# A change to a kernel

A Trainium2 kernel in raw Bass. Each change is traced through the code before it is run; then its result is given, and at the end why.

## The inputs

From the reference program:

~~~python
kernel_name = 'mk_xattn_ffn_d1_seqx_r4_a5bc08'
~~~

The reference program's inputs, by name, type and shape:

~~~text
x: float32 [8, 256, 256]
ctx_1024: float32 [8, 77, 256]
mask_Bx1xSxS2_ik1: int32 [8, 1, 256, 77]
L0_xattn_Wq: float32 [256, 256]
L0_xattn_bq: float32 [256]
L0_xattn_Wk: float32 [256, 256]
L0_xattn_bk: float32 [256]
L0_xattn_Wv: float32 [256, 256]
L0_xattn_bv: float32 [256]
L0_xattn_Wo: float32 [256, 256]
L0_xattn_bo: float32 [256]
L0_ffn_w_router: float32 [16, 256]
L0_ffn_gate_up_proj: float32 [16, 256, 1024]
L0_ffn_down_proj: float32 [16, 512, 256]
L0_ffn_w_gate: float32 [512, 256]
L0_ffn_w_up: float32 [512, 256]
L0_ffn_w_down: float32 [256, 512]
~~~

## The kernel

This version passes the check below. Parts that the changes do not touch are left out, as marked.

~~~python
from contextlib import ExitStack
import concourse.bass as bass
from concourse import mybir
F32 = mybir.dt.float32
F16 = mybir.dt.float16
BF16 = mybir.dt.bfloat16
I32 = mybir.dt.int32
ALU = mybir.AluOpType
ACT = mybir.ActivationFunctionType
AX_X = mybir.AxisListType.X
P = 128
EPS = 1e-5
MASKED = -1000000000.0
VISIBLE = 3e38
S_LAG = 2
T_LAG = 4
V_LAG = 8
EARLY = 3
TS = 32
NG = 4
SETS = 2
CODES = 32
def xattn_moe(nc, x, ctxT, mask, wqkvoT, qkbias, vobias, wrT, wguT, wdT, wexp, out):
    B, S, D = x.shape
    K = ctxT.shape[3]
    DC = D // P
    QT = S // P
    T = B * S
    NTT = T // P
    H = 16
    HD = D // H
    HC = H // DC
    HU = HC // 2
    HALF = P // 2
    HG = 2 * HD
    SCALE = HD ** -0.5
    E = wexp.shape[0]
    EW = wrT.shape[2]
    FF = wdT.shape[1] * P
    FC = FF // P
    NL = SETS * NG
    TPS = -(-((T + E * (TS - 1)) // TS) // NL)
    NT = NL * TPS
    NSTEP = SETS * TPS
    TILES_E = T / (E * TS) + 0.5
    USUAL = [min(E - 1, int(l * TPS / TILES_E)) for l in range(NL)]
    UB = QT * H // HU
    UT = UB // QT
    NE = B - EARLY
    R = B - NE
    assert UB == 8 and DC == 2 and QT == 2 and E == 16 and NTT == 16 and FC == 4 and B == 8 and NSTEP == 20
    ctx = ExitStack()
    with ctx:
        def sb(name, shape, dt=F32):
            return ctx.enter_context(nc.sbuf_tensor(name, shape, dt))
        def sem(name):
            return ctx.enter_context(nc.semaphore(name))
        rows = nc.dram_tensor("rows", [T, D + 1], F32, kind="Internal").ap()
        base = nc.dram_tensor("base", [T, D], F32, kind="Internal").ap()
        ps = ctx.enter_context(nc.psum_tensor("ps", [P, 8, 512], F32))
# ... lines 61 to 80 left out
        gu_w, d_w = DC * 2 * FF, FC * D
# ... lines 82 to 85 left out
        def carve(n, parts=P):
            at = taken[0]
            taken[0] += n
            assert taken[0] <= NG * (gu_w + d_w)
            return arena[0:parts, at:at + n]
# ... lines 91 to 95 left out
        w_gu = sb("w_gu", [P, DC, 2 * FF])
        w_d = sb("w_d", [P, FC, D])
# ... lines 98 to 116 left out
        rden = [sb(f"rden{s}", [P, HU]) for s in range(UB)]
        probT = [(carve(HU * P, K) if s < 4 else spread[0:K, (s - 4) * HU * P:(s - 3) * HU * P]).rearrange("k (h n) -> k h n", h=HU) for s in range(UB)]
        attT = sb("attT", [P, DC, S])
        x1 = sb("x1", [P, NTT, D])
        bn6b = sb("bn6b", [P, QT, 6])
        mvb = sb("mvb", [P, QT, 2])
# ... lines 123 to 125 left out
        score = sb("score", [P, NTT])
        xn2T = sb("xn2T", [P, DC, T])
        top_l = sb("top_l", [P, NTT])
        pick = sb("pick", [P, NTT, E])
# ... lines 130 to 150 left out
        at_tile = sb("at_tile", [P, NTT, NT], F16)
        tile_c = sb("tile_c", [1, NL, TPS])
        tile_new = sb("tile_new", [1, NL, TPS])
        usual = sb("usual", [1, NL])
        tile_code = sb("tile_code", [1, NL, TPS])
        digit = sb("digit", [1, SETS, NG, TPS])
        step_f = sb("step_f", [1, SETS, TPS])
        step_word = sb("step_word", [1, SETS, TPS], I32)
        token = sb("token", [P, NSTEP], I32)
        gated = [sb(f"gated{s}", [P, S]) for s in range(2)]
        act_g = [sb(f"act_g{s}", [P, 512]) for s in range(2)]
        hT = [sb(f"hT{s}", [P, FC, S]) for s in range(2)]
        w_egu = [own[c][:, 0:gu_w] for c in range(NG)] + [arena[:, c * gu_w:(c + 1) * gu_w] for c in range(NG)]
        w_ed = [own[c][:, gu_w:gu_w + d_w] for c in range(NG)] + [
            arena[:, NG * gu_w + c * d_w:NG * gu_w + (c + 1) * d_w] for c in range(NG)]
        xs = [sb(f"xs{s}", [P, D + 1]) for s in range(2)]
        logitT = qT[0][:, :, :].rearrange("p c n -> p (c n)")
        xsT = qT[0][:, 0, :].rearrange("p (c n) -> p c n", c=DC)
        ys = [qT[s][:, 1, :] for s in range(2)]
        xb = [attT[:, s, :] for s in range(2)]
        act_e, h_e = act_g
        hT_e = hT[0][:, 0:2, :].rearrange("p a n -> p (a n)").rearrange("p (k n) -> p k n", k=FC)
        wk_in, wq_in, wv_in, wo_in, w_ffn_in = sem("wk_in"), sem("wq_in"), sem("wv_in"), sem("wo_in"), sem("w_ffn_in")
        bqk_in, bvo_in, k_psum = sem("bqk_in"), sem("bvo_in"), sem("k_psum")
        x_ready = [sem(f"x_ready{s}") for s in range(2)]
        ctx_ready = [sem(f"ctx_ready{s}") for s in range(2)]
        mask_ready = [sem(f"mask_ready{s}") for s in range(2)]
        const_base, const_ready, bq_ready, const_dve = sem("const_base"), sem("const_ready"), sem("bq_ready"), sem("const_dve")
        ln_step, ve_ready, rstd_ready, xn_ready = sem("ln_step"), sem("ve_ready"), sem("rstd_ready"), sem("xn_ready")
        xres_ready, seen_ready, cap_ready = sem("xres_ready"), sem("seen_ready"), sem("cap_ready")
        vz_zero, val_ready, vals_ready = sem("vz_zero"), sem("val_ready"), sem("vals_ready")
# ... lines 182 to 185 left out
        rden_ready, normalised = sem("rden_ready"), sem("normalised")
        attT_out, y_psum, x1_added = sem("attT_out"), sem("y_psum"), sem("x1_added")
        ln2_step, ve2_ready, rstd2_ready, xn2_ready = sem("ln2_step"), sem("ve2_ready"), sem("rstd2_ready"), sem("xn2_ready")
        xn2T_psum, xn2T_out, l_psum = sem("xn2T_psum"), sem("xn2T_out"), sem("l_psum")
        lT_psum, lT_out = sem("lT_psum"), sem("lT_out")
        route_step, top_ready, eneg_ready, onehot_ready = sem("route_step"), sem("top_ready"), sem("eneg_ready"), sem("onehot_ready")
        cnt_psum, places_ready, tile_e_ready = sem("cnt_psum"), sem("places_ready"), sem("tile_e_ready")
        upto_ready, seen_psum, tile_p_ready, tile_psum = sem("upto_ready"), sem("seen_psum"), sem("tile_p_ready"), sem("tile_psum")
        tok_psum, token_ready, score_stored = sem("tok_psum"), sem("token_ready"), sem("score_stored")
        rows_stored = [sem(f"rows_stored{s}") for s in range(2)]
        zero_ready, xs_zero = sem("zero_ready"), sem("xs_zero")
        gu_psum, silu_done, h_ready, d_psum, shared_added = sem("gu_psum"), sem("silu_done"), sem("h_ready"), sem("d_psum"), sem("shared_added")
        early_psum, early_tanh, early_gated, early_h, early_down, early_added = (sem(n) for n in (
            "early_psum", "early_tanh", "early_gated", "early_h", "early_down", "early_added"))
        score_ready = sem("score_ready")
        gu_in = [sem(f"gu_in{a}") for a in range(SETS)]
        d_in = [sem(f"d_in{a}") for a in range(SETS)]
        xs_in = [sem(f"xs_in{s}") for s in range(2)]
        xs_scaled, xsT_psum, xsT_out = sem("xs_scaled"), sem("xsT_psum"), sem("xsT_out")
        egate_psum, egu_psum, esilu_done, eh_ready = sem("egate_psum"), sem("egu_psum"), sem("esilu_done"), sem("eh_ready")
        ehT_psum, ehT_out, ed_psum, ys_ready = sem("ehT_psum"), sem("ehT_out"), sem("ed_psum"), sem("ys_ready")
        ys_out = [sem(f"ys_out{s}") for s in range(2)]
        xb_in = [sem(f"xb_in{s}") for s in range(2)]
        base_stored, xb_init = sem("base_stored"), sem("xb_init")
        parted = [sem(f"parted{i}") for i in range(3)]
        block = ctx.enter_context(nc.Block())
        def batches(eng, body):
            for n in range(EARLY):
                body(n // 2, n % 2, n)
            with eng.Fori(1, B // 2 - 1) as i:
                body(i, 1, None)
                body(i + 1, 0, None)
            body(B // 2 - 1, 1, B - 1)
        def unit_at(q, s, k):
            if k >= 0:
                return q, s, k
            return (q, 0, k + UB) if s else (q - 1, 1, k + UB)
        @block.sync
        def _(sp):
# ... lines 225 to 229 left out
            def load_batch(b):
                s = b % 2
                sp.dma_start(ctx_in[s][:, :, :], ctxT[b]).then_inc(ctx_ready[s], 16)
                sp.dma_start(x_in[s], x[b].rearrange("(t p) d -> p t d", p=P)).then_inc(x_ready[s], 16)
                sp.dma_start(mask_in[s][:, :, :], mask[b, 0].rearrange("(t p) k -> p t k", p=P)).then_inc(mask_ready[s], 16)
            load_batch(1)
            sp.dma_start(w_qkvo[:, 3:4], wqkvoT[:, 3:4]).then_inc(wo_in, 16)
            sp.dma_start(w_r[:, :, :], wrT).then_inc(w_ffn_in, 16)
            sp.dma_start(w_gu[:, :, :], wguT).then_inc(w_ffn_in, 16)
            sp.dma_start(w_d[:, :, :], wdT).then_inc(w_ffn_in, 16)
            def store_rows(eng, b):
                eng.wait_ge(xn2_ready, QT * (b + 1))
                eng.dma_start(rows[b * S:(b + 1) * S, 0:D].rearrange("(t p) d -> p t d", p=P),
                              xn2_now[b % 2][:, :, :]).then_inc(rows_stored[b % 2], 16)
# ... lines 244 to 252 left out
            def store_base(g):
                sp.wait_ge(early_added, g + 1)
                sp.dma_start(base[g * S:(g + 1) * S].rearrange("(t p) d -> p t d", p=P),
                             x1[:, QT * g:QT * (g + 1), :]).then_inc(base_stored, 16)
            def load_usual(a):
                for c in range(NG):
                    sp.dma_start(w_egu[a * NG + c], wexp[USUAL[a * NG + c], :, 0:gu_w]).then_inc(gu_in[a], 16)
                for c in range(NG):
                    sp.dma_start(w_ed[a * NG + c], wexp[USUAL[a * NG + c], :, gu_w:gu_w + d_w]).then_inc(d_in[a], 16)
            load_usual(0)
            for g in range(NE):
                store_base(g)
                if 1 <= g <= 3:
                    store_rows(sp, g + 2)
            store_rows(sp, B - 2)
            sp.wait_ge(y_psum, B)
            load_usual(1)
            sp.wait_ge(tile_e_ready, 1)
            def wanted(a, u):
                word = sp.value_load(step_word[0:1, a, bass.ds(u, 1)], min_val=0, max_val=CODES ** NG - 1)
                codes = [word >> (5 * c) for c in range(NG)]
                return [(sp.snap((code & (E - 1)) * (P * (gu_w + d_w))), sp.snap((code >> 4) & 1)) for code in codes]
            flat = wexp.rearrange("e p n -> (e p n)")
            def weights_of(at):
                return flat[bass.ds(at, P * (gu_w + d_w))].rearrange("(p n) -> p n", p=P)
            def load_gate_up(a, experts):
                for c, (at, new) in enumerate(experts):
                    sp.dma_start(w_egu[a * NG + c], weights_of(at)[:, 0:gu_w], cond=new).then_inc(gu_in[a], 16)
            def load_down(a, experts):
                for c, (at, new) in enumerate(experts):
                    sp.dma_start(w_ed[a * NG + c], weights_of(at)[:, gu_w:gu_w + d_w], cond=new).then_inc(d_in[a], 16)
            first = [wanted(a, 0) for a in range(SETS)]
            for a in range(SETS):
                sp.wait_ge(gu_in[a], 16 * NG)
                load_gate_up(a, first[a])
            for a in range(SETS):
                sp.wait_ge(d_in[a], 16 * NG)
                load_down(a, first[a])
            def gate_up_again(i):
                experts = wanted(i % SETS, i // SETS)
                sp.wait_ge(egu_psum, i - SETS + 1)
                load_gate_up(i % SETS, experts)
                return experts
            def down_again(i, experts):
                sp.wait_ge(ed_psum, i - SETS + 1)
                load_down(i % SETS, experts)
            now = gate_up_again(SETS)
            for i in range(SETS, NSTEP - 1):
                then = gate_up_again(i + 1)
                down_again(i, now)
                now = then
            down_again(NSTEP - 1, now)
        @block.gpsimd
        def _(pool):
            pool.memset(zeros[:, :], 0.0).then_inc(zero_ready, 1)
            for s in range(2):
                pool.memset(xs[s][:, :], 0.0).then_inc(xs_zero, 1)
            pool.memset(ident[:, :], 0.0).then_inc(const_base, 1)
            pool.memset(ones[:, :], 1.0).then_inc(const_base, 1)
            pool.memset(neghalf[:, :], -0.5).then_inc(const_ready, 1)
            pool.memset(not_before[:, :], 0.0).then_inc(const_base, 1)
            pool.wait_ge(const_base, 3)
            pool.affine_select(out=ident[:, :], in_=ident[:, :], compare_op=ALU.not_equal, fill=1.0,
# ... lines 316 to 347 left out
            def rstd_first(q, s):
                pool.wait_ge(ve_ready, 2 * q + (s + 1))
                pool.tensor_tensor(rstd[:, :], var_eps[:, :], neghalf[:, 0:QT], ALU.pow).then_inc(rstd_ready, 1)
            def rstd_second(q, s):
                pool.wait_ge(ve2_ready, 2 * q + (s + 1))
                pool.tensor_tensor(rstd2[:, :], var_eps2[:, :], neghalf[:, 0:QT], ALU.pow).then_inc(rstd2_ready, 1)
            def keep_residual(q, s):
                b = 2 * q + s
                pool.tensor_tensor(x1[:, bass.ds(QT * b, QT), :], x_in[s][:, :, :],
                                   b_vo[:, 1:2, :].to_broadcast([P, QT, D]), ALU.add).then_inc(xres_ready, 1)
            def spread_keys(q, s, c):
                b = 2 * q + s
                if c == 0:
                    pool.wait_ge(kv_out, DC * (b + 1))
                pool.tensor_tensor(kblk[s][:, c], kT[:, c:c + 1, :].to_broadcast([P, HU, K]),
                                   halfblk[:, :].rearrange("p (h o) -> p h o", o=1).to_broadcast([P, HU, K]),
                                   ALU.mult).then_inc(kblk_ready, 1)
            def place_values(q, s, n):
                b = 2 * q + s
                pool.wait_ge(val_ready, b + 1)
                if n in (0, 1):
                    pool.wait_ge(vz_zero, 2)
                else:
                    pool.wait_ge(pv_done, UB // 2 * (b - 1))
                pairs = lambda a: a.rearrange("k (p a d) -> k p a d", a=2, d=HD)
                pool.tensor_tensor(vz[s][:, :, :].rearrange("k (p a) (b d) -> k p (a b) d", a=2, b=2)[:, :, 0:4:3, :],
                                   pairs(val[:, :]), pairs(zeros[0:K, :]), ALU.add).then_inc(vals_ready, 1)
            def normalise(q, s, k):
                pool.wait_ge(rden_ready, UB * (2 * q + s) + (k + 1))
                pool.tensor_tensor(prob[k][:, :, :], prob[k][:, :, :],
                                   rden[k][:, :].rearrange("p (h o) -> p h o", o=1).to_broadcast([P, HU, K]),
                                   ALU.mult).then_inc(normalised, 1)
            def batch(q, s, n):
                nq, ns = (q + 1, 0) if s else (q, 1)
                for k in range(UB):
# ... lines 383 to 396 left out
                    if k == UB - 1:
                        place_values(nq, ns, None if n is None else n + 1)
            rstd_first(0, 0)
            for c in range(DC):
# ... lines 401 to 409 left out
            def apart(i, j):
                if j > 0:
                    pool.wait_ge(parted[i], j)
                pool.tensor_tensor(pool_carrier[:, i:i + 1], neghalf[0:1, 0:1], neghalf[0:1, 0:1], ALU.add).then_inc(parted[i], 1)
            def token_of(i):
                at = (i % SETS) * TPS + i // SETS
                return bass.IndirectOffsetOnAxis(ap=token[:, at:at + 1], axis=0)
            def gather_rows(i):
                if i >= 2:
                    pool.wait_ge(xsT_psum, i - 1)
                apart(0, i)
                pool.indirect_dma_start(xs[i % 2][:, :], None, rows, token_of(i),
                                        bounds_check=T - 1, oob_is_err=False).then_inc(xs_in[i % 2], 16)
            def gather_base(i):
                if i >= 2:
                    pool.wait_ge(ys_ready, i - 1)
                apart(1, i)
                pool.indirect_dma_start(xb[i % 2], None, base, token_of(i),
                                        bounds_check=T - 1, oob_is_err=False).then_inc(xb_in[i % 2], 16)
            def scatter_out(i):
                pool.wait_ge(ys_ready, i + 1)
                apart(2, i)
                pool.indirect_dma_start(tokens, token_of(i), ys[i % 2], None,
                                        bounds_check=T - 1, oob_is_err=False).then_inc(ys_out[i % 2], 16)
            for s in range(2):
                pool.memset(xb[s], 0.0).then_inc(xb_init, 1)
            pool.wait_ge(xb_init, 2)
            pool.wait_ge(xs_zero, 2)
            for s in range(2):
                pool.wait_ge(rows_stored[s], 16 * B // 2)
            pool.wait_ge(score_stored, 16)
            pool.wait_ge(token_ready, 1)
            for i in range(3):
                gather_rows(i)
            pool.wait_ge(base_stored, 16 * B)
            gather_base(0)
            for i in range(NSTEP + 1):
                if 3 <= i + 2 < NSTEP:
                    gather_rows(i + 2)
                if i > 0:
                    scatter_out(i - 1)
                if i + 1 < NSTEP:
                    gather_base(i + 1)
            for s in range(2):
                pool.wait_ge(ys_out[s], 16 * TPS)
        @block.tensor
        def _(pe):
            def project_k(s):
                for c in range(DC):
                    for k in range(DC):
                        mm = pe.matmul(ps[:, bank_m[0], c * K:(c + 1) * K], w_qkvo[:, 1, k, c * P:(c + 1) * P],
                                       ctx_in[s][:, k, :], start=(k == 0), stop=(k == DC - 1))
                return mm
            def project_v(s, bank, at):
                for k in range(DC):
                    mm = pe.matmul(ps[0:K, bank, at:at + D], ctx_in[s][:, k, :], w_qkvo[:, 2, k, :],
                                   start=(k == 0), stop=(k == DC - 1))
                mm.then_inc(kv_psum, 1)
            def transpose_xn(q, s):
                b = 2 * q + s
                pe.wait_ge(xn_ready, 2 * (b + 1))
                for c in range(DC):
                    for t in range(QT):
                        mm = pe.transpose(ps[:, bank_m[1], c * S + t * P:c * S + (t + 1) * P],
                                          xn[:, t, c * P:(c + 1) * P], ident[:, :])
                mm.then_inc(xnT_psum, 1)
            def project_q(q, s, bank):
                b = 2 * q + s
                if bank != bank_o:
                    pe.wait_ge(val_ready, b + 1)
                pe.wait_ge(xnT_out, b + 1)
                for c in range(DC):
                    for k in range(DC):
                        mm = pe.matmul(ps[:, bank, c * S:(c + 1) * S], w_qkvo[:, 0, k, c * P:(c + 1) * P],
                                       xnT[:, k, :], start=(k == 0), stop=(k == DC - 1))
                mm.then_inc(q_psum, 1)
# ... lines 486 to 498 left out
            def transpose_prob(q, s, k, started):
                u = UB * (2 * q + s) + k
                pe.wait_ge(normalised, u + 1)
                if started:
                    pe.wait_ge(pt_out, u - 1)
                for h in range(HU):
                    mm = pe.transpose(ps[0:K, bank_pt[k % 2], h * P:(h + 1) * P], prob[k][:, h, :], ident[:, :])
                mm.then_inc(pt_psum, 1)
# ... lines 507 to 521 left out
            def project_out(q, s, last):
                b = 2 * q + s
                pe.wait_ge(attT_out, b + 1)
                if last:
                    pe.wait_ge(x1_added, b)
                else:
                    pe.wait_ge(xnT_out, b + 3)
                for t in range(QT):
                    for k in range(DC):
                        mm = pe.matmul(ps[:, bank_m[1], t * D:(t + 1) * D], attT[:, k, t * P:(t + 1) * P], w_qkvo[:, 3, k, :],
                                       start=(k == 0), stop=(k == DC - 1))
                mm.then_inc(y_psum, 1)
            def early_transpose(g, ns):
                pe.wait_ge(xn2_ready, QT * (g + 1))
                if not isinstance(g, int) or g > 0:
                    pe.wait_ge(early_added, g)
                for c in range(DC):
                    for t in range(QT):
                        mm = pe.transpose(ps[:, bank_f, c * S + t * P:c * S + (t + 1) * P],
                                          xn2_now[ns][:, t, c * P:(c + 1) * P], ident[:, :])
                mm.then_inc(xn2T_psum, 1)
            def early_gate_up(g, m, bank):
                for part in range(2):
                    col = part * FF + m * P
                    for k in range(DC):
                        mm = pe.matmul(ps[:, bank, part * S:(part + 1) * S], w_gu[:, k, col:col + P],
                                       xn2T[:, k, bass.ds(g * S, S)], start=(k == 0), stop=(k == DC - 1))
                mm.then_inc(early_psum, 1)
            def early_down_tile(hs, t):
                for k in range(FC):
                    mm = pe.matmul(ps[:, bank_f, t * D:(t + 1) * D], hT[hs][:, k, t * P:(t + 1) * P], w_d[:, k, :],
                                   start=(k == 0), stop=(k == FC - 1))
                mm.then_inc(early_down, 1)
            def early(q, s, k, last):
# ... lines 556 to 560 left out
                if k == 3:
                    pe.wait_ge(early_h, FC * g + 1)
                    early_gate_up(g, 1, bank_f)
                if k == 4:
# ... lines 565 to 567 left out
                if k == 5:
                    pe.wait_ge(early_h, FC * g + 2)
                    early_gate_up(g, 3, bank_f)
                if k == 6:
                    pe.wait_ge(early_h, FC * g + FC)
                    early_down_tile(1 - s, 0)
            def batch(q, s, n):
# ... lines 575 to 624 left out
            def router(g):
                pe.wait_ge(xn2T_out, g + 1)
                for t in range(QT * g, QT * (g + 1)):
                    for k in range(DC):
                        mm = pe.matmul(ps[:, bank_l, t * EW:t * EW + E], xn2T[:, k, t * P:(t + 1) * P], w_r[:, k, 0:E],
                                       start=(k == 0), stop=(k == DC - 1))
                return mm
            def logits_ahead():
                pe.wait_ge(xn2T_out, B - 1)
                for k in range(DC):
                    for c in range(NG):
                        n = 2 * S if c < NG - 1 else S
                        mm = pe.matmul(ps[c * EW:(c + 1) * EW, bank_lT, 0:n], w_r[:, k, :],
                                       xn2T[:, k, 2 * S * c:2 * S * c + n], start=(k == 0), stop=(k == DC - 1))
                mm.then_inc(lT_psum, 1)
            def transpose_logits():
                pe.wait_ge(lT_out, 2)
                spots = ps[:, bank_l, :].rearrange("p (c t e) -> p t c e", c=NG, t=2 * QT)
                for t in range(2 * QT):
                    n = NG if t < QT else NG - 1
                    pe.transpose(spots[:, t, 0:n, :], logitT[0:n * EW, t * P:(t + 1) * P], ident[0:n * EW, 0:n * EW])
            def transpose_xn2(g):
                pe.wait_ge(xn2_ready, QT * (g + 1))
                for c in range(DC):
                    for t in range(QT):
                        mm = pe.transpose(ps[:, bank_x2[g - NE], c * S + t * P:c * S + (t + 1) * P],
                                          xn2_now[g % 2][:, t, c * P:(c + 1) * P], ident[:, :])
                mm.then_inc(xn2T_psum, 1)
            def gate_up(g, n, first, between=None):
                if not first:
                    pe.wait_ge(h_ready, 2 * g - 1 + n)
                for part, bank in ((0, bank_g[n]), (1, bank_u[n])):
                    for m in range(2):
                        col = part * FF + (2 * n + m) * P
                        for k in range(DC):
                            mm = pe.matmul(ps[:, bank, m * S:(m + 1) * S], w_gu[:, k, col:col + P],
                                           xn2T[:, k, bass.ds((g + NE) * S, S)], start=(k == 0), stop=(k == DC - 1))
                    mm.then_inc(gu_psum, 1)
                    if part == 0 and between is not None:
                        between()
            def down(g, s, first):
                pe.wait_ge(h_ready, 2 * (g + 1))
                if not first:
                    pe.wait_ge(shared_added, g - 1)
                for t in range(QT):
                    for k in range(FC):
                        mm = pe.matmul(ps[:, bank_d[s], t * D:(t + 1) * D], hT[s][:, k, t * P:(t + 1) * P], w_d[:, k, :],
                                       start=(k == 0), stop=(k == FC - 1))
                mm.then_inc(d_psum, 1)
            pe.wait_ge(early_added, NE)
            for k in range(UB, UB + V_LAG):
                if k % 2 == 0:
# ... lines 677 to 679 left out
                if k == UB:
                    transpose_xn2(NE)
                if k == UB + 2:
                    pe.wait_ge(s_masked, UB * B)
                    transpose_xn2(NE + 1)
            logits_ahead()
            project_out(q7, 1, True)
# ... lines 687 to 699 left out
            def find_tiles():
                pe.wait_ge(tile_p_ready, 1)
                pe.matmul(ps[0:1, bank_tok, tiles_at:tiles_at + NT], tile_p[:, :], ident[0:NT, 0:NT], start=True, stop=True).then_inc(tile_psum, 1)
            def find_tokens():
                pe.wait_ge(places_ready, 1)
                for t in range(NTT):
                    for c in range(NG):
                        mm = pe.matmul(ps[c * TS:(c + 1) * TS, bank_tok, 0:NSTEP].rearrange("p (a u) -> p a u", a=SETS), id_row[:, t, :],
                                       at_tile[:, t, :].rearrange("p (a c u) -> p c a u", a=SETS, c=NG)[:, c],
                                       start=(t == 0), stop=(t == NTT - 1))
                mm.then_inc(tok_psum, 1)
            gate_up(1, 0, False, find_tiles)
            down(0, 0, True)
            gate_up(1, 1, False, find_tokens)
            gate_up(2, 0, False)
            down(1, 1, True)
            gate_up(2, 1, False)
            def transpose_rows(i, s):
                pe.wait_ge(xs_scaled, i + 1)
                for c in range(DC):
                    mm = pe.transpose(ps[:, bank_tx, c * P:(c + 1) * P], xs[s][:, c * P:(c + 1) * P], ident[:, :])
                mm.then_inc(xsT_psum, 1)
            def expert_gate_up(i, a, u):
                pe.wait_ge(gu_in[a], 16 * NG * (u + 2))
                pe.wait_ge(xsT_out, i + 1)
                for part, bank, done in ((0, bank_eg, egate_psum), (1, bank_eu, egu_psum)):
                    for k in range(DC):
                        for c in range(NG):
                            col = k * 2 * FF + part * FF
                            mm = pe.matmul(ps[c * TS:(c + 1) * TS, bank, 0:FF], xsT[:, k, c * TS:(c + 1) * TS],
                                           w_egu[a * NG + c][:, col:col + FF], start=(k == 0), stop=(k == DC - 1))
                    mm.then_inc(done, 1)
            def transpose_hidden(i):
                pe.wait_ge(eh_ready, i + 1)
                for m in range(FC):
                    mm = pe.transpose(ps[:, bank_th, m * P:(m + 1) * P], h_e[:, m * P:(m + 1) * P], ident[:, :])
                mm.then_inc(ehT_psum, 1)
            def expert_down(i, a, u, first2):
                pe.wait_ge(d_in[a], 16 * NG * (u + 2))
                pe.wait_ge(ehT_out, i + 1)
                if not first2:
                    pe.wait_ge(ys_ready, i - 1)
                for k in range(FC):
                    for c in range(NG):
                        mm = pe.matmul(ps[c * TS:(c + 1) * TS, bank_d[a], 0:D], hT_e[:, k, c * TS:(c + 1) * TS],
                                       w_ed[a * NG + c][:, k * D:(k + 1) * D], start=(k == 0), stop=(k == FC - 1))
                mm.then_inc(ed_psum, 1)
            transpose_rows(0, 0)
            down(R - 1, (R - 1) % 2, False)
            pe.wait_ge(h_ready, 2 * R)
            expert_gate_up(0, 0, 0)
            pe.wait_ge(shared_added, R)
            transpose_rows(1, 1)
            transpose_hidden(0)
            def two_steps(m, first):
                expert_gate_up(2 * m + 1, 1, m)
                expert_down(2 * m, 0, m, first)
                transpose_rows(2 * m + 2, 0)
                transpose_hidden(2 * m + 1)
                expert_gate_up(2 * m + 2, 0, m + 1)
                expert_down(2 * m + 1, 1, m, first)
                transpose_rows(2 * m + 3, 1)
                transpose_hidden(2 * m + 2)
            two_steps(0, True)
            with pe.Fori(1, TPS - 1) as m:
                two_steps(m, False)
            last = NSTEP - 1
            expert_gate_up(last, 1, TPS - 1)
            expert_down(last - 1, 0, TPS - 1, False)
# ... lines 769 to 771 left out
        def _(act):
            def read_xnT(q, s):
                act.wait_ge(xnT_psum, 2 * q + (s + 1))
                act.activation(xnT[:, :, :].rearrange("p c n -> p (c n)"), ps[:, bank_m[1], :], ACT.Copy).then_inc(xnT_out, 1)
            def read_q(q, s, bank):
                act.wait_ge(q_psum, 2 * q + (s + 1))
                for c in range(DC):
                    act.activation(qT[s][:, c, :], ps[:, bank, c * S:(c + 1) * S], ACT.Identity,
                                   bias=bq_scaled[:, c:c + 1], scale=SCALE).then_inc(q_out, 1)
            def read_attT(q, s):
                b = 2 * q + s
                act.wait_ge(pv_done, UB // 2 * (b + 1))
                if not isinstance(b, int) or b > 0:
                    act.wait_ge(y_psum, b)
                act.activation(attT[:, :, :].rearrange("p c n -> p (c n)"), ps[:, bank_o, :], ACT.Copy).then_inc(attT_out, 1)
            def exponential(q, s, k):
                act.wait_ge(s_top, UB * (2 * q + s) + (k + 1))
                for h in range(HU):
                    ins = act.activation(prob[k][:, h, :], prob[k][:, h, :], ACT.Exp, bias=negtop[k][:, h:h + 1])
                ins.then_inc(exp_done, 1)
            def read_probT(q, s, k, started):
                b = 2 * q + s
                act.wait_ge(pt_psum, UB * b + (k + 1))
                if started:
                    act.wait_ge(pv_done, UB // 2 * (b - 1) + (k // 2 + 1))
                act.activation(probT[k][:, :, :].rearrange("p h n -> p (h n)"), ps[0:K, bank_pt[k % 2], :],
                               ACT.Copy).then_inc(pt_out, 1)
            def read_xn2T(g, bank):
                act.wait_ge(xn2T_psum, g + 1)
                act.activation(xn2T[:, :, bass.ds(g * S, S)], ps[:, bank, :].rearrange("p (c n) -> p c n", c=DC),
                               ACT.Copy).then_inc(xn2T_out, 1)
            def gate_tanh(g, m, bank):
                act.wait_ge(early_psum, FC * g + (m + 1))
                act.activation(act_g[m % 2][:, 0:S], ps[:, bank, 0:S], ACT.Tanh, scale=0.5).then_inc(early_tanh, 1)
            def batch(q, s, n):
# ... lines 807 to 810 left out
                for k in range(UB):
# ... lines 812 to 821 left out
                    if k >= T_LAG or n != 0:
                        read_probT(*unit_at(q, s, k - T_LAG), n not in (0, 1) or (n == 1 and k >= T_LAG))
                    if k == 2 and n != B - 1:
                        read_xnT(nq, ns)
# ... lines 826 to 840 left out
            for k in range(UB, UB + T_LAG):
                read_probT(B // 2 - 1, 1, k - T_LAG, True)
                if k in (UB, UB + 2):
                    g = NE + (k - UB) // 2
                    read_xn2T(g, bank_x2[g - NE])
            read_attT(B // 2 - 1, 1)
            act.wait_ge(lT_psum, 1)
            act.activation(logitT[:, 0:S], ps[:, bank_lT, 0:S], ACT.Copy).then_inc(lT_out, 1)
            act.activation(logitT[0:(NG - 1) * EW, S:2 * S], ps[0:(NG - 1) * EW, bank_lT, S:2 * S], ACT.Copy).then_inc(lT_out, 1)
            read_xn2T(B - 1, bank_x2[B - 1 - NE])
            act.wait_ge(xn2_ready, QT * B)
            act.dma_start(rows[(B - 1) * S:B * S, 0:D].rearrange("(t p) d -> p t d", p=P),
                          xn2_now[1][:, :, :]).then_inc(rows_stored[1], 16)
            act.wait_ge(top_ready, 1)
            act.activation(eneg[:, :], top_l[:, :], ACT.Exp, scale=-1.0).then_inc(eneg_ready, 1)
            def silu(g, n, started):
                act.wait_ge(gu_psum, 4 * g + 2 * n + 1)
                if started:
                    act.wait_ge(h_ready, 2 * g - 1 + n)
                act.activation(act_g[n][:, :], ps[:, bank_g[n], :], ACT.Silu).then_inc(silu_done, 1)
            silu(0, 0, False)
            act.wait_ge(score_ready, 1)
            act.dma_start(rows[:, D:D + 1].rearrange("(t p) d -> p t d", p=P),
                          score[:, :].rearrange("p (t o) -> p t o", o=1), allow_slow_non_contiguous=True).then_inc(score_stored, 16)
            def store_base(g):
                act.wait_ge(shared_added, g + 1 - NE)
                act.dma_start(base[g * S:(g + 1) * S].rearrange("(t p) d -> p t d", p=P),
                              x1[:, QT * g:QT * (g + 1), :]).then_inc(base_stored, 16)
            silu(0, 1, False)
            for g in range(1, R):
                silu(g, 0, True)
                silu(g, 1, True)
            def scale_rows(i, s, u):
                act.wait_ge(xs_in[s], 16 * (u + 1))
                act.activation(xs[s][:, 0:D], xs[s][:, 0:D], ACT.Identity, scale=xs[s][:, D:D + 1]).then_inc(xs_scaled, 1)
            def read_xsT(i):
                act.wait_ge(xsT_psum, i + 1)
                act.activation(xsT.rearrange("p c n -> p (c n)"), ps[:, bank_tx, 0:DC * P], ACT.Copy).then_inc(xsT_out, 1)
            def gate(i):
                act.wait_ge(egate_psum, i + 1)
                act.activation(act_e[:, :], ps[:, bank_eg, :], ACT.Silu).then_inc(esilu_done, 1)
            def read_hT(i):
                act.wait_ge(ehT_psum, i + 1)
                act.activation(hT_e.rearrange("p k n -> p (k n)"), ps[:, bank_th, :], ACT.Copy).then_inc(ehT_out, 1)
            scale_rows(0, 0, 0)
            read_xsT(0)
            for g in range(NE, B):
                store_base(g)
            act.wait_ge(h_ready, 2 * R)
# ... lines 890 to 893 left out
            with act.Fori(0, TPS - 1) as m:
# ... lines 895 to 901 left out
                read_hT(2 * m + 2)
            gate(NSTEP - 1)
            read_hT(NSTEP - 1)
        @block.vector
        def _(dve):
            def apart():
                dve.memset(carrier[:, :], 0.0)
            def ln1_stats(q, s):
                b = 2 * q + s
                dve.wait_ge(x_ready[s], 16 * (q + 1))
                for t in range(QT):
                    dve.bn_stats(bn6[:, t, :], x_in[s][:, t, :]).then_inc(ln_step, 1)
                dve.wait_ge(ln_step, 4 * b + 2)
                apart()
                for t in range(QT):
                    dve.bn_aggr(mv[:, t, :], bn6[:, t, :]).then_inc(ln_step, 1)
                dve.wait_ge(ln_step, 4 * b + 4)
                dve.tensor_scalar(var_eps[:, :], mv[:, :, 1], EPS, None, ALU.add).then_inc(ve_ready, 1)
            def ln1_apply(q, s, started):
                b = 2 * q + s
                dve.wait_ge(rstd_ready, b + 1)
                if started:
                    dve.wait_ge(xnT_psum, b)
                for t in range(QT):
                    dve.tensor_scalar(xn[:, t, :], x_in[s][:, t, :], mv[:, t, 0:1], rstd[:, t:t + 1],
                                      ALU.subtract, ALU.mult).then_inc(xn_ready, 1)
            def read_mask(q, s):
                b = 2 * q + s
                dve.wait_ge(mask_ready[s], 16 * (q + 1))
                dve.tensor_scalar(seen[:, :, :], mask_in[s][:, :, :], 0.0, VISIBLE, ALU.not_equal, ALU.mult).then_inc(seen_ready, 1)
                dve.wait_ge(seen_ready, b + 1)
                dve.tensor_scalar(cap[s][:, :, :], seen[:, :, :], MASKED, None, ALU.add).then_inc(cap_ready, 1)
            def read_k():
                for c in range(DC):
                    dve.tensor_scalar(kT[:, c, :], ps[:, bank_m[0], c * K:(c + 1) * K], b_qk[:, 1, c:c + 1], None,
                                      ALU.add).then_inc(kv_out, 1)
            def read_v(bank, at):
                dve.tensor_tensor(val[:, :], ps[0:K, bank, at:at + D], b_vo[0:K, 0, :], ALU.add).then_inc(val_ready, 1)
            def read_kv(q, s):
                b = 2 * q + s
                dve.wait_ge(kv_psum, b + 1)
                dve.wait_ge(kblk_ready, DC * b)
                dve.wait_ge(vals_ready, b)
                read_k()
                read_v(bank_m[0], 2 * K)
            def mask_scores(q, s, k, started):
                b = 2 * q + s
                u = UB * b + k
                t = k // UT
                if k == 0:
                    dve.wait_ge(cap_ready, b + 1)
                dve.wait_ge(s_psum, u + 1)
                if started:
                    dve.wait_ge(pt_psum, u - 7)
                dve.tensor_tensor(prob[k][:, :, :], ps[:, bank_s[k % 2], 0:HU * K].rearrange("p (h k) -> p h k", h=HU),
                                  cap[s][:, t:t + 1, :].to_broadcast([P, HU, K]), ALU.min).then_inc(s_masked, 1)
            def find_top(q, s, k):
                dve.wait_ge(s_masked, UB * (2 * q + s) + (k + 1))
                dve.tensor_reduce(negtop[k][:, :], prob[k][:, :, :], AX_X, ALU.max, negate=True).then_inc(s_top, 1)
            def sum_prob(q, s, k):
                dve.wait_ge(exp_done, UB * (2 * q + s) + (k + 1))
                dve.tensor_reduce(den[k][:, :], prob[k][:, :, :], AX_X, ALU.add).then_inc(den_ready, 1)
            def invert(q, s, k):
                dve.wait_ge(den_ready, UB * (2 * q + s) + (k + 1))
                dve.reciprocal(rden[k][:, :], den[k][:, :]).then_inc(rden_ready, 1)
            def add_attention(q, s):
# ... lines 968 to 974 left out
                for t in range(QT):
                    dve.bn_stats(bn6b[:, t, :], x1[:, bass.ds(QT * b + t, 1), :].rearrange("p o d -> p (o d)")).then_inc(ln2_step, 1)
                dve.wait_ge(ln2_step, 4 * b + 2)
                apart()
# ... lines 979 to 982 left out
            def ln2_apply(q, s):
                b = 2 * q + s
                dve.wait_ge(rstd2_ready, b + 1)
                if isinstance(b, int) and b >= NE:
                    dve.wait_ge(rows_stored[s], 16 * (b // 2))
                if isinstance(b, int) and b == B - 1:
                    dve.wait_ge(xn2T_psum, B - 2)
                for t in range(QT):
                    dve.tensor_scalar(xn2_now[s][:, t, :], x1[:, bass.ds(QT * b + t, 1), :].rearrange("p o d -> p (o d)"), mvb[:, t, 0:1],
                                      rstd2[:, t:t + 1], ALU.subtract, ALU.mult).then_inc(xn2_ready, 1)
            def early_hidden(q, s, m, bank):
                g = 2 * q + (s - EARLY)
                done = FC * g + (m + 1)
                dve.wait_ge(early_tanh, done)
                dve.scalar_tensor_tensor(gated[m % 2][:, :], act_g[m % 2][:, 0:S], 1.0, ps[:, bank, 0:S],
                                         ALU.add, ALU.mult).then_inc(early_gated, 1)
                dve.wait_ge(early_gated, done)
                dve.tensor_tensor(hT[1 - s][:, m, :], ps[:, bank, S:2 * S], gated[m % 2][:, :], ALU.mult).then_inc(early_h, 1)
            def add_early(q, s):
                g = 2 * q + (s - EARLY)
                dve.wait_ge(early_down, QT * (g + 1))
                here = x1[:, bass.ds(QT * g, QT), :]
                dve.scalar_tensor_tensor(here, ps[:, bank_f, :].rearrange("p (t d) -> p t d", t=QT), 0.5, here,
                                         ALU.mult, ALU.add).then_inc(early_added, 1)
# ... lines 1007 to 1061 left out
            def step(ins):
                ins.then_inc(route_step, 1)
                steps[0] += 1
                dve.wait_ge(route_step, steps[0])
            def over_e(ap):
                return ap.rearrange("p (t o) -> p t o", o=1).to_broadcast([P, NTT, E])
            def over_t(ap):
                return ap.rearrange("p (o e) -> p o e", o=1).to_broadcast([P, NTT, E])
# ... lines 1070 to 1084 left out
            def hidden_out(g, n, s):
                dve.wait_ge(silu_done, 2 * g + n + 1)
                dve.wait_ge(gu_psum, 4 * g + 2 * n + 2)
                dve.tensor_tensor(hT[s][:, 2 * n:2 * n + 2, :].rearrange("p m n -> p (m n)"), act_g[n][:, :],
                                  ps[:, bank_u[n], :], ALU.mult).then_inc(h_ready, 1)
            def add_shared(g, s):
                dve.wait_ge(d_psum, g + 1)
                here = x1[:, bass.ds(QT * (g + NE), QT), :]
                dve.tensor_tensor(here, ps[:, bank_d[s], :].rearrange("p (t d) -> p t d", t=QT), here, ALU.add).then_inc(shared_added, 1)
# ... lines 1094 to 1103 left out
            def by_expert(a):
                return a.rearrange("p t e -> p (t e)").rearrange("p (e t) -> p e t", e=E)
# ... lines 1106 to 1127 left out
            def one_of(a, n):
                return a.rearrange("p (t o) -> p t o", o=1).to_broadcast([P, NTT, n])
            def over_tokens(a, n):
                return a.rearrange("p (o n) -> p o n", o=1).to_broadcast([P, NTT, n])
# ... lines 1132 to 1139 left out
            dve.wait_ge(tok_psum, 1)
            dve.tensor_scalar(token[:, :], ps[:, bank_tok, 0:NSTEP], float(T), None, ALU.add).then_inc(token_ready, 1)
            hidden_out(1, 1, 1)
            for g in range(2, R):
# ... lines 1144 to 1148 left out
            def expert_hidden(i):
                dve.wait_ge(esilu_done, i + 1)
                dve.wait_ge(egu_psum, i + 1)
                dve.tensor_tensor(h_e[:, :], act_e[:, :], ps[:, bank_eu, :], ALU.mult).then_inc(eh_ready, 1)
            def expert_rows(i, a, u, first2):
                dve.wait_ge(ed_psum, i + 1)
                if not first2:
                    dve.wait_ge(ys_out[a], 16 * u)
                dve.wait_ge(xb_in[a], 16 * (u + 1))
                dve.tensor_tensor(ys[a], ps[:, bank_d[a], 0:D], xb[a], ALU.add).then_inc(ys_ready, 1)
            def two_steps(m, first):
                expert_hidden(2 * m + 1)
                expert_rows(2 * m, 0, m, first)
                expert_hidden(2 * m + 2)
                expert_rows(2 * m + 1, 1, m, first)
# ... lines 1164 to 1170 left out
_OUT = ((8, 256, 256), "float32")
def _chunked(np, w, p=128):
    *lead, r, c = w.shape
    w = w.reshape(*lead, r // p, p, c)
    return np.ascontiguousarray(np.swapaxes(w, -3, -2))
def kernel(x, ctx_1024, mask_Bx1xSxS2_ik1, L0_xattn_Wq, L0_xattn_bq, L0_xattn_Wk, L0_xattn_bk, L0_xattn_Wv,
# ... lines 1177 to 1185 left out
    experts = gate_up.shape[0]
# ... lines 1187 to 1200 left out
    for name, v in arrays.items():
        v = arrays[name] = np.ascontiguousarray(v)
        args.append(nc.dram_tensor(name, v.shape, mybir.dt.from_np(v.dtype), kind="ExternalInput").ap())
    args.append(nc.dram_tensor("out", _OUT[0], mybir.dt.from_np(np.dtype(_OUT[1])), kind="ExternalOutput").ap())
# ... lines 1205 to 1208 left out
~~~

## The check

Each version is built for the chip and then run in the instruction-level simulator with its race detector on. The run must end, and the outputs must be finite and agree with the reference within bounds. A version can fail by a data race, a semaphore race, a deadlock, NaN or inf, wrong values, a read of memory that it has not written, or a refusal by the build. The simulator fills memory that was never written with NaN and refuses most reads of bytes that still belong to an earlier tile.

## Change 1, to the kernel above

~~~diff
--- before.py
+++ after.py
@@ -163,6 +163,10 @@
         w_egu = [own[c][:, 0:gu_w] for c in range(NG)] + [arena[:, c * gu_w:(c + 1) * gu_w] for c in range(NG)]
         w_ed = [own[c][:, gu_w:gu_w + d_w] for c in range(NG)] + [
             arena[:, NG * gu_w + c * d_w:NG * gu_w + (c + 1) * d_w] for c in range(NG)]
+        more_gu, more_d = sb("more_gu", [P, gu_w]), sb("more_d", [P, d_w])
+        later_gu = [xn2T[:, 0, :], xn2T[:, 1, :], w_gu[:, :, :].rearrange("p c n -> p (c n)"), more_gu[:, :]]
+        later_d = [x1[:, 0:NTT // 4, :].rearrange("p t d -> p (t d)"), x1[:, NTT // 4:NTT // 2, :].rearrange("p t d -> p (t d)"),
+                   w_d[:, :, :].rearrange("p k d -> p (k d)"), more_d[:, :]]
         xs = [sb(f"xs{s}", [P, D + 1]) for s in range(2)]
         logitT = qT[0][:, :, :].rearrange("p c n -> p (c n)")
         xsT = qT[0][:, 0, :].rearrange("p (c n) -> p c n", c=DC)
@@ -198,6 +202,7 @@
         early_psum, early_tanh, early_gated, early_h, early_down, early_added = (sem(n) for n in (
             "early_psum", "early_tanh", "early_gated", "early_h", "early_down", "early_added"))
         score_ready = sem("score_ready")
+        later_gu_in, later_d_in = sem("later_gu_in"), sem("later_d_in")
         gu_in = [sem(f"gu_in{a}") for a in range(SETS)]
         d_in = [sem(f"d_in{a}") for a in range(SETS)]
         xs_in = [sem(f"xs_in{s}") for s in range(2)]
@@ -206,7 +211,7 @@
         ehT_psum, ehT_out, ed_psum, ys_ready = sem("ehT_psum"), sem("ehT_out"), sem("ed_psum"), sem("ys_ready")
         ys_out = [sem(f"ys_out{s}") for s in range(2)]
         xb_in = [sem(f"xb_in{s}") for s in range(2)]
-        base_stored, xb_init = sem("base_stored"), sem("xb_init")
+        base_stored, base_last, xb_init = sem("base_stored"), sem("base_last"), sem("xb_init")
         parted = [sem(f"parted{i}") for i in range(3)]
         block = ctx.enter_context(nc.Block())
         def batches(eng, body):
@@ -275,29 +280,41 @@
             flat = wexp.rearrange("e p n -> (e p n)")
             def weights_of(at):
                 return flat[bass.ds(at, P * (gu_w + d_w))].rearrange("(p n) -> p n", p=P)
-            def load_gate_up(a, experts):
+            def load_gate_up(a, experts, u):
+                homes, landed = (later_gu, later_gu_in) if a == 0 and u > 0 else (w_egu[a * NG:(a + 1) * NG], gu_in[a])
                 for c, (at, new) in enumerate(experts):
-                    sp.dma_start(w_egu[a * NG + c], weights_of(at)[:, 0:gu_w], cond=new).then_inc(gu_in[a], 16)
-            def load_down(a, experts):
+                    sp.dma_start(homes[c], weights_of(at)[:, 0:gu_w], cond=new).then_inc(landed, 16)
+            def load_down(a, experts, u):
+                homes, landed = (later_d, later_d_in) if a == 0 and u > 0 else (w_ed[a * NG:(a + 1) * NG], d_in[a])
                 for c, (at, new) in enumerate(experts):
-                    sp.dma_start(w_ed[a * NG + c], weights_of(at)[:, gu_w:gu_w + d_w], cond=new).then_inc(d_in[a], 16)
+                    sp.dma_start(homes[c], weights_of(at)[:, gu_w:gu_w + d_w], cond=new).then_inc(landed, 16)
             first = [wanted(a, 0) for a in range(SETS)]
             for a in range(SETS):
                 sp.wait_ge(gu_in[a], 16 * NG)
-                load_gate_up(a, first[a])
+                load_gate_up(a, first[a], 0)
             for a in range(SETS):
                 sp.wait_ge(d_in[a], 16 * NG)
-                load_down(a, first[a])
+                load_down(a, first[a], 0)
             def gate_up_again(i):
                 experts = wanted(i % SETS, i // SETS)
                 sp.wait_ge(egu_psum, i - SETS + 1)
-                load_gate_up(i % SETS, experts)
+                load_gate_up(i % SETS, experts, i // SETS)
                 return experts
             def down_again(i, experts):
                 sp.wait_ge(ed_psum, i - SETS + 1)
-                load_down(i % SETS, experts)
-            now = gate_up_again(SETS)
-            for i in range(SETS, NSTEP - 1):
+                load_down(i % SETS, experts, i // SETS)
+            second = [at for at, new in wanted(0, 1)]
+            for c in (NG - 1, *range(NG - 1)):
+                if c == 0:
+                    sp.wait_ge(gu_psum, 4 * R)
+                sp.dma_start(later_gu[c], weights_of(second[c])[:, 0:gu_w]).then_inc(later_gu_in, 16)
+            sp.wait_ge(base_stored, 16 * NE)
+            for c in (NG - 1, *range(NG - 1)):
+                if c == 2:
+                    sp.wait_ge(d_psum, R)
+                sp.dma_start(later_d[c], weights_of(second[c])[:, gu_w:gu_w + d_w]).then_inc(later_d_in, 16)
+            now = gate_up_again(SETS + 1)
+            for i in range(SETS + 1, NSTEP - 1):
                 then = gate_up_again(i + 1)
                 down_again(i, now)
                 now = then
@@ -441,7 +458,8 @@
             pool.wait_ge(token_ready, 1)
             for i in range(3):
                 gather_rows(i)
-            pool.wait_ge(base_stored, 16 * B)
+            pool.wait_ge(base_stored, 16 * NE)
+            pool.wait_ge(base_last, 16 * R)
             gather_base(0)
             for i in range(NSTEP + 1):
                 if 3 <= i + 2 < NSTEP:
@@ -720,14 +738,19 @@
                     mm = pe.transpose(ps[:, bank_tx, c * P:(c + 1) * P], xs[s][:, c * P:(c + 1) * P], ident[:, :])
                 mm.then_inc(xsT_psum, 1)
             def expert_gate_up(i, a, u):
-                pe.wait_ge(gu_in[a], 16 * NG * (u + 2))
+                if a == 0 and not (isinstance(u, int) and u == 0):
+                    homes = later_gu
+                    pe.wait_ge(later_gu_in, 16 * NG * u)
+                else:
+                    homes = w_egu[a * NG:(a + 1) * NG]
+                    pe.wait_ge(gu_in[a], 16 * NG * (u + 2))
                 pe.wait_ge(xsT_out, i + 1)
                 for part, bank, done in ((0, bank_eg, egate_psum), (1, bank_eu, egu_psum)):
                     for k in range(DC):
                         for c in range(NG):
                             col = k * 2 * FF + part * FF
                             mm = pe.matmul(ps[c * TS:(c + 1) * TS, bank, 0:FF], xsT[:, k, c * TS:(c + 1) * TS],
-                                           w_egu[a * NG + c][:, col:col + FF], start=(k == 0), stop=(k == DC - 1))
+                                           homes[c][:, col:col + FF], start=(k == 0), stop=(k == DC - 1))
                     mm.then_inc(done, 1)
             def transpose_hidden(i):
                 pe.wait_ge(eh_ready, i + 1)
@@ -735,14 +758,19 @@
                     mm = pe.transpose(ps[:, bank_th, m * P:(m + 1) * P], h_e[:, m * P:(m + 1) * P], ident[:, :])
                 mm.then_inc(ehT_psum, 1)
             def expert_down(i, a, u, first2):
-                pe.wait_ge(d_in[a], 16 * NG * (u + 2))
+                if a == 0 and not (isinstance(u, int) and u == 0):
+                    homes = later_d
+                    pe.wait_ge(later_d_in, 16 * NG * u)
+                else:
+                    homes = w_ed[a * NG:(a + 1) * NG]
+                    pe.wait_ge(d_in[a], 16 * NG * (u + 2))
                 pe.wait_ge(ehT_out, i + 1)
                 if not first2:
                     pe.wait_ge(ys_ready, i - 1)
                 for k in range(FC):
                     for c in range(NG):
                         mm = pe.matmul(ps[c * TS:(c + 1) * TS, bank_d[a], 0:D], hT_e[:, k, c * TS:(c + 1) * TS],
-                                       w_ed[a * NG + c][:, k * D:(k + 1) * D], start=(k == 0), stop=(k == FC - 1))
+                                       homes[c][:, k * D:(k + 1) * D], start=(k == 0), stop=(k == FC - 1))
                 mm.then_inc(ed_psum, 1)
             transpose_rows(0, 0)
             down(R - 1, (R - 1) % 2, False)
@@ -865,7 +893,7 @@
             def store_base(g):
                 act.wait_ge(shared_added, g + 1 - NE)
                 act.dma_start(base[g * S:(g + 1) * S].rearrange("(t p) d -> p t d", p=P),
-                              x1[:, QT * g:QT * (g + 1), :]).then_inc(base_stored, 16)
+                              x1[:, QT * g:QT * (g + 1), :]).then_inc(base_last, 16)
             silu(0, 1, False)
             for g in range(1, R):
                 silu(g, 0, True)
~~~

### Trace

1. Hunks, in order.
- Buffers: adds `more_gu` and `more_d`, plus the views `later_gu` (`xn2T` halves, `w_gu`, `more_gu`) and `later_d` (`x1` tiles 0–3 and 4–7, `w_d`, `more_d`).
- Semaphores: adds `later_gu_in`, `later_d_in` and `base_last`.
- SP: `load_gate_up` and `load_down` take `u`; set 0 with `u > 0` goes to the later homes. An unconditional load of set 0's step u=1 is added, and the loop starts at `SETS + 1`.
- Pool: the wait on `base_stored` 16*B is split into `base_stored` 16*NE and `base_last` 16*R.
- PE: `expert_gate_up` and `expert_down` choose homes and the wait by `a` and `u`.
- ACT: `store_base` increments `base_last`.

2. Shapes. D=256, FF=512, T=2048, B=8, EARLY=3, so NE=5 and R=3. `gu_w` = 2*2*512 = 2048 and `d_w` = 4*256 = 1024. `xn2T[:, 0, :]` has 2048 columns, `w_gu` flattened 2*1024 = 2048, `x1[:, 0:4, :]` flattened 4*256 = 1024, `w_d` 4*256 = 1024. Every home has the width of its DMA source. All begin in partition 0 and step partitions in dim 0 only, as the Trainium skill's SBUF page requires; fp32 stays fp32, so SP's DMA needs no cast. Matmul operands are contiguous column slices of SBUF.

3. Space. The two new buffers take 8192 + 4096 = 12288 bytes per partition. The declarations of `arena`, `own` and others are left out, so the total cannot be formed. The bulk of the new weights is placed in existing buffers; a residual risk stays here.

4. Is `xn2T` free when SP overwrites it? The order of c is 3, 0, 1, 2. Home 3 is `more_gu`, fresh, so it needs no wait. At c=0 SP executes `sp.wait_ge(gu_psum, 4 * R)`, 12. Each `gate_up` increments `gu_psum` twice; g=0..2 and n=0..1 give 12 in all, so the wait holds only after the last shared gate/up matmul. Its printed readers on PE are `early_gate_up`, `router`, `logits_ahead` and `gate_up`. The Trainium skill's TensorE page says matmuls complete in program order. The router's matmuls also had to finish before `tile_e_ready`, which SP awaited earlier. ACT's writes through `read_xn2T` precede via `xn2T_out`. The same wait covers `w_gu`, read only by `early_gate_up` and `gate_up`. That closes the four gate/up homes as far as printed lines go.

5. Is `x1` tiles 0–7 free? They belong to batches 0..3. SP's `store_base` covers g=0..4, each a DMA with +16 on `base_stored`; its wait is `early_added` g+1, so the DVE additions are in. `sp.wait_ge(base_stored, 16 * NE)` = 80 is the full count of exactly these five DMAs now that ACT uses `base_last`. Had ACT still incremented `base_stored`, 80 could have been met by a mixture; the split removes that. DVE's `ln2_apply` reads of these tiles come before `xn2_ready`, which feeds the early transposes and then `early_added`. `add_shared` touches tiles from QT*NE = 10 upward, disjoint from 0–7. Closed by the 80.

6. Is `w_d` free? Before c=2 SP waits `d_psum` R = 3. `down` runs for g=0,1,2, one increment each, and `early_down_tile` precedes them on PE. After 3, no printed line reads `w_d`. Home 3, `more_d`, is fresh.

7. Pool counts. `base_stored` ends at 80 and ACT's g=5,6,7 give `base_last` 48 = 16*R. Both waits are the full totals, so `gather_base(0)` follows all eight stores.

8. Semaphore values. TPS = 10: ceil((2048+16*31)/32) = 80 tiles over 8 lanes. Step 0 (a=0,u=0): PE waits `gu_in[0]` 128 = usual 64 + first 64, from `w_egu[0:4]`. Step 2 (u=1): `later_gu_in` 64, the four second DMAs. Step 4 (u=2): 128, from `gate_up_again(4)`. Step 18 (u=9): 576 = 64 + 8*64 for i=4,6..18. Set 1: step 3 waits `gu_in[1]` 192 = usual + first + i=3. `later_d_in` counts likewise, i=4..18. No wait wants more than is posted.

9. Can later increments meet an earlier wait? `gate_up_again(4)` waits `egu_psum` 3, posted by PE's step 2 after its wait on 64. `down_again(4)` waits `ed_psum` 3, after PE's wait on `later_d_in` 64. The next four DMAs are thus ordered behind each wait, and behind the reads of the homes they overwrite.

10. Which branch does PE trace? `two_steps(0, True)` calls `expert_down(0, 0, 0, ...)` with integer 0, giving `w_ed`, and `expert_gate_up(2, 0, 1)`, giving the later homes. In `Fori(1, TPS - 1)` `m` is not an int, so `not (...)` is true: later homes, correct since m is at least 1. The tail `expert_down(last - 1, 0, TPS - 1, False)` has u=9, later. SP's test `a == 0 and u > 0` uses Python ints and agrees.

11. Does a skipped conditional load leave a wrong expert? The `new` flag compares a lane's tile with its predecessor; the code that forms it is left out. For u=1 the load is unconditional, so each later home holds u=1's expert even if its flag is 0. From u=2 a flag of 0 keeps the contents of u-1 in the same home. The address is `(code & (E - 1))` times one expert, within `wexp`. Values stay right.

12. Deadlock? SP now blocks on `gu_psum` 12 and `d_psum` 3. PE reaches `down(R - 1)` before any expert wait on `later_gu_in`; what precedes it needs `xs_scaled` 1, hence row gathers gated by `rows_stored`, `score_stored` and `token_ready`. SP's row stores are already issued. ACT's `store_base(7)` needs `shared_added` 3, given by that same down. Then SP waits `egu_psum` 2 (step 1), whose `gu_in[1]` 128 is loaded before. `gate_up_again(4)` needs step 2, fed by second; `down_again(3)` needs `ed_psum` 2, from step 1's down. A middle trip, i=10: `gate_up_again(11)` waits 10, step 9's gate; `down_again(10)` waits 9, step 8's down. No cycle. The final `down_again(19)`, after the loop, feeds the last step.

13. Registers. `second` calls `wanted(0, 1)` once, where the old code called it inside `gate_up_again(SETS)`; the number of loads is unchanged.

14. Weighing. No printed line gives a race, a missing count or a cycle. The riskiest new access is the DMA over `x1` tiles 0–7 and `xn2T`; it is closed by `sp.wait_ge(base_stored, 16 * NE)` and `sp.wait_ge(gu_psum, 4 * R)`. Remaining doubt is the 12 KiB of space and unseen aliases. The forecast is that the version passes.

Verdict before the run: it passes the check (chance of passing: 84 in 100).

### Result

The version passed the check. It also gave the right result on a Trainium2 chip.

## Why change 1 passed

A near version failed with a semaphore race:

~~~text
SemaphoreRace: PE (I-4525) waits for semaphore $187 gu_in0 >= 128, which can be met by SP (I-186) (incremented it to 80), SP (I-205) (incremented it to 96), SP (I-224) (incremented it to 112), SP (I-243) (incremented it to 128) and also by SP (I-186) (incremented it to 80), SP (I-243) (incremented it to 128), SP (I-443) (incremented it to 176), SP (I-452) (incremented it to 192): on hardware the wait may pass after either.
~~~

From that version to this one:

~~~diff
--- before.py
+++ after.py
@@ -203,4 +203,5 @@
             "early_psum", "early_tanh", "early_gated", "early_h", "early_down", "early_added"))
         score_ready = sem("score_ready")
+        later_gu_in, later_d_in = sem("later_gu_in"), sem("later_d_in")
         gu_in = [sem(f"gu_in{a}") for a in range(SETS)]
         d_in = [sem(f"d_in{a}") for a in range(SETS)]
@@ -281,11 +282,11 @@
                 return flat[bass.ds(at, P * (gu_w + d_w))].rearrange("(p n) -> p n", p=P)
             def load_gate_up(a, experts, u):
-                homes = later_gu if a == 0 and u > 0 else w_egu[a * NG:(a + 1) * NG]
+                homes, landed = (later_gu, later_gu_in) if a == 0 and u > 0 else (w_egu[a * NG:(a + 1) * NG], gu_in[a])
                 for c, (at, new) in enumerate(experts):
-                    sp.dma_start(homes[c], weights_of(at)[:, 0:gu_w], cond=new).then_inc(gu_in[a], 16)
+                    sp.dma_start(homes[c], weights_of(at)[:, 0:gu_w], cond=new).then_inc(landed, 16)
             def load_down(a, experts, u):
-                homes = later_d if a == 0 and u > 0 else w_ed[a * NG:(a + 1) * NG]
+                homes, landed = (later_d, later_d_in) if a == 0 and u > 0 else (w_ed[a * NG:(a + 1) * NG], d_in[a])
                 for c, (at, new) in enumerate(experts):
-                    sp.dma_start(homes[c], weights_of(at)[:, gu_w:gu_w + d_w], cond=new).then_inc(d_in[a], 16)
+                    sp.dma_start(homes[c], weights_of(at)[:, gu_w:gu_w + d_w], cond=new).then_inc(landed, 16)
             first = [wanted(a, 0) for a in range(SETS)]
             for a in range(SETS):
@@ -307,10 +308,10 @@
                 if c == 0:
                     sp.wait_ge(gu_psum, 4 * R)
-                sp.dma_start(later_gu[c], weights_of(second[c])[:, 0:gu_w]).then_inc(gu_in[0], 16)
+                sp.dma_start(later_gu[c], weights_of(second[c])[:, 0:gu_w]).then_inc(later_gu_in, 16)
             sp.wait_ge(base_stored, 16 * NE)
             for c in (NG - 1, *range(NG - 1)):
                 if c == 2:
                     sp.wait_ge(d_psum, R)
-                sp.dma_start(later_d[c], weights_of(second[c])[:, gu_w:gu_w + d_w]).then_inc(d_in[0], 16)
+                sp.dma_start(later_d[c], weights_of(second[c])[:, gu_w:gu_w + d_w]).then_inc(later_d_in, 16)
             now = gate_up_again(SETS + 1)
             for i in range(SETS + 1, NSTEP - 1):
@@ -738,6 +739,10 @@
                 mm.then_inc(xsT_psum, 1)
             def expert_gate_up(i, a, u):
-                homes = later_gu if a == 0 and not (isinstance(u, int) and u == 0) else w_egu[a * NG:(a + 1) * NG]
-                pe.wait_ge(gu_in[a], 16 * NG * (u + 2))
+                if a == 0 and not (isinstance(u, int) and u == 0):
+                    homes = later_gu
+                    pe.wait_ge(later_gu_in, 16 * NG * u)
+                else:
+                    homes = w_egu[a * NG:(a + 1) * NG]
+                    pe.wait_ge(gu_in[a], 16 * NG * (u + 2))
                 pe.wait_ge(xsT_out, i + 1)
                 for part, bank, done in ((0, bank_eg, egate_psum), (1, bank_eu, egu_psum)):
@@ -754,6 +759,10 @@
                 mm.then_inc(ehT_psum, 1)
             def expert_down(i, a, u, first2):
-                homes = later_d if a == 0 and not (isinstance(u, int) and u == 0) else w_ed[a * NG:(a + 1) * NG]
-                pe.wait_ge(d_in[a], 16 * NG * (u + 2))
+                if a == 0 and not (isinstance(u, int) and u == 0):
+                    homes = later_d
+                    pe.wait_ge(later_d_in, 16 * NG * u)
+                else:
+                    homes = w_ed[a * NG:(a + 1) * NG]
+                    pe.wait_ge(d_in[a], 16 * NG * (u + 2))
                 pe.wait_ge(ehT_out, i + 1)
                 if not first2:
~~~

It could most easily have broken in the completion counts of set 0. SP issues the four step-2 gate/up loads (`second`) while PE may still stand at step 0's wait for 128 on `gu_in[0]`. The only guard among them, `sp.wait_ge(gu_psum, 4 * R)`, is met by the last shared `gate_up`, which PE issues before `expert_gate_up(0, 0, 0)`; it does not show that PE has passed the wait, nor that the loads which the wait counts have landed.

In the near version those loads also incremented `gu_in[0]`: usual 64, first 64, second up to 192. The message's two sets are I-186, I-205, I-224, I-243 (80 to 128) against I-186, I-243, I-443, I-452. The last two, counted to 176 and 192, are likely `second`'s third and fourth loads. Two of step 0's own loads could then be missing at 128. The DMA page gives the reason: when DMAs in flight share one semaphore, a later one's increments can fill the count that a wait means for an earlier one, since completion is not FIFO per issuing engine.

Here `.then_inc(later_gu_in, 16)` takes those loads off `gu_in[0]`, which ends at 128, exactly what PE awaits; `later_d_in` does the same for the down weights. Within `later_gu_in`, 64 comes only from `second`: `gate_up_again(4)` waits for `egu_psum` 3, which PE posts after passing that wait.

The trace in hindsight. Steps 8 and 9 decided it. Step 8 counts 128 on `gu_in[0]` as usual 64 plus first 64, and 64 on `later_gu_in` as the four `second` loads; step 9 orders the next loads behind `egu_psum` 3 and `ed_psum` 3. Neither asks what would happen if `second` shared `gu_in[0]`, the fault the near run met, so the reason for the new semaphores is only implied.

Step 8 misquotes one formula: the code floors 2544 / 32 to 79 and rounds 79 / 8 up, where the step rounds 2544 / 32 up to 80; TPS is 10 either way.

Step 3 (space) and step 11 (how the flag is formed) rested on left-out lines, and steps 4 and 12 partly so. The pass settles the build's space, the absence of a deadlock in that run and the values on the check's inputs. The separate chip run gave the right result. The near version on a chip: not run.

To carry over. When loads are prefetched earlier into new buffers, check whether their increments can land both before a consumer has passed its wait on the same semaphore and before the increments that the wait counts have all landed; a guard on the buffers being free does not order that wait if the guard can be met before the consumer has passed the wait.
